# A change to a kernel

A Trainium2 kernel in raw Bass. Each change is traced through the code before it is run; then its result is given, and at the end why.

## The inputs

From the reference program:

~~~python
kernel_name = 'mk_adj_resnorm_d2_adj_512_0deb7c'
_drawn_inputs = setup_inputs
def setup_inputs(seed: int = 0):
    np.random.seed(seed)
    _w = jnp.asarray
    def _rec_inputs():
        import jax
        import jax.numpy as jnp
        _gk = jax.random.key(seed)
        x = -0.0005207 + 1.001 * jax.random.normal(jax.random.fold_in(_gk, 1), (4096, 512), jnp.float32)
        _a = jax.random.bernoulli(jax.random.fold_in(_gk, 2), 0.00195312, (4096, 4096))
        _a = jnp.logical_or(_a, jnp.swapaxes(_a, -1, -2))
        _a = jnp.logical_or(_a, jnp.eye(4096, dtype=bool))
        adj = _a.astype(jnp.int32)
        return x, adj
    x, adj = _rec_inputs()
    def _L0_gnn_setup():
        import jax, jax.numpy as jnp
        import numpy as np
        ALPHA = 0.2
        NEG_FILL = -9000000000000000.0
        key = jax.random.key(seed)
        k1, k2, k3, k4 = jax.random.split(key, 4)
        N, D, H, F = (4096, 512, 8, 64)
        h = jax.random.normal(k1, (N, D), dtype=jnp.float32)
        adj = jax.random.randint(k2, (N, N), 0, 2, dtype=jnp.int32)
        W = jax.random.normal(k3, (H, D, F), dtype=jnp.float32) * (1.0 / np.sqrt(D))
        a = jax.random.normal(k4, (H, 2 * F), dtype=jnp.float32) * 0.1
        return {'h': h, 'adj': adj, 'W': W, 'a': a}
    _L0_gnn_all = _L0_gnn_setup()
    _L0_gnn_in = {k: v for k, v in _L0_gnn_all.items() if k in ('W', 'a', )}
    del _L0_gnn_all
    def _L1_gnn_setup():
        import jax, jax.numpy as jnp
        import numpy as np
        HEAD_SIZE = 8
        QK_DIM = 512
        V_DIM = 512
        N = 4096
        ATT_DIM = QK_DIM // HEAD_SIZE
        SCALE = ATT_DIM ** (-0.5)
        NEG_FILL = jnp.float32(-9000000000000000.0)
        key = jax.random.key(seed)
        k1, k2, k3, k4 = jax.random.split(key, 4)
        x1 = jax.random.normal(k1, (N, QK_DIM), dtype=jnp.float32)
        x2 = jax.random.normal(k2, (N, QK_DIM), dtype=jnp.float32)
        v = jax.random.normal(k3, (N, V_DIM), dtype=jnp.float32)
        adj = jax.random.randint(k4, (N, N), 0, 2, dtype=jnp.int32)
        return {'x1': x1, 'x2': x2, 'v': v, 'adj': adj}
    _L1_gnn_all = _L1_gnn_setup()
    _L1_gnn_in = {k: v for k, v in _L1_gnn_all.items() if k in ('x2', 'v', )}
    del _L1_gnn_all
    return {
        "x": x,
        "adj": adj,
        "L0_gnn_W": _L0_gnn_in["W"],
        "L0_gnn_a": _L0_gnn_in["a"],
        "L1_gnn_x2": _L1_gnn_in["x2"],
        "L1_gnn_v": _L1_gnn_in["v"],
    }
def setup_inputs(seed=0):
    import zlib
    import numpy as np
    out = dict(_drawn_inputs(seed))
    spreads = {}
    factors = {}
    for name, (base, spread) in spreads.items():
        noise = np.random.default_rng([zlib.crc32(name.encode()), seed]).standard_normal(out[name].shape)
        drawn = base * np.exp(spread * noise) if base else spread * noise
        out[name] = jnp.asarray(drawn.astype(out[name].dtype))
    for name, factor in factors.items():
        out[name] = (out[name] * factor).astype(out[name].dtype)
    return out
~~~

## The kernel

This version passes the check below. Parts that the changes do not touch are left out, as marked.

~~~python
from contextlib import ExitStack
import numpy as np
import concourse.bass as bass
from concourse import mybir
P = 128
ALU = mybir.AluOpType
ACT = mybir.ActivationFunctionType
F32 = mybir.dt.float32
F16 = mybir.dt.float16
BF16 = mybir.dt.bfloat16
I32 = mybir.dt.int32
AX_X = mybir.AxisListType.X
RMAX = bass.bass_isa.ReduceOp.max
# ... lines 14 to 20 stand in the diff
LOG_W_UP = float(8 * np.log(2.0))
HALVES = ((0, 0), (1, 0), (0, 1))
def bass_gat_then_masked_attention(
    nc: bass.Bass,
    x: bass.AP,
    adj: bass.AP,
    W: bass.AP,
    a: bass.AP,
    x2: bass.AP,
    v: bass.AP,
    out: bass.AP,
):
    N, D = x.shape
    H, _, F = W.shape
    C = D // P
    NT = N // P
    SUB = 4
    IB = SUB * P
    NB = N // IB
    G = 4
    F1 = F + 1
    UW = 2 * F1
    PAIRS = NT // 2
# ... lines 44 to 49 stand in the diff
    uw_d = nc.dram_tensor("uw_scratch", (H, P, NT, 2 * UW), F16, kind="Internal").ap()
    kT_d = nc.dram_tensor("kT_scratch", (H, P, N), F16, kind="Internal").ap()
    v_d = nc.dram_tensor("v_scratch", (H, P, NT, 2 * F1), F16, kind="Internal").ap()
    src_d = nc.dram_tensor("src_scratch", (H, N), F32, kind="Internal").ap()
    x_t = x.rearrange("(t p) d -> t p d", p=P)
    x2_t = x2.rearrange("(t p) d -> t p d", p=P)
    v_t = v.rearrange("(t p) d -> t p d", p=P)
    x_b = x.rearrange("(b s p) d -> b p s d", s=SUB, p=P)
    out_b = out.rearrange("(b s p) d -> b p s d", s=SUB, p=P)
    adj_b = adj.rearrange("(b s p) j -> b p s j", s=SUB, p=P)
    with ExitStack() as whole:
        def sb(stack, name, shape, dt):
            return stack.enter_context(nc.sbuf_tensor(name, shape, dt))
        def ps(stack, name, shape, dt):
            return stack.enter_context(nc.psum_tensor(name, shape, dt))
        def sem(stack, name):
            return stack.enter_context(nc.semaphore(name))
        ident = sb(whole, "ident", [P, P], F32)
        ident16 = sb(whole, "ident16", [P, P], F16)
        identb = sb(whole, "identb", [P, P], BF16)
        maskI = sb(whole, "maskI", [P, P], BF16)
        dst_up = sb(whole, "dst_up", [P, NT, H], F32)
        pos_w = sb(whole, "pos_w", [P, NT, H], F32)
        neg_w = sb(whole, "neg_w", [P, NT, H], F32)
        kmax2 = sb(whole, "kmax2", [P, H], F32)
        adjT = sb(whole, "adjT", [P, NT, IB], BF16)
        with ExitStack() as prep:
            Wsb = sb(prep, "Wsb", [P, C, D], F32)
# ... lines 78 to 80 left out
            Wh = sb(prep, "Wh", [P, 2, C, D], F16)
            Wah = sb(prep, "Wah", [P, 2, C, 2 * H], F16)
            xT = sb(prep, "xT", [P, 2, C, N], F16)
            loads = sb(prep, "loads", [P, 2 * G * D], F32)
            x_s = loads[:, 0 : G * D].rearrange("p (k d) -> p k d", k=G)
            k_s = loads[:, G * D :].rearrange("p (k d) -> p k d", k=G)
            tw = loads[:, 0 : 4 * H * F1].rearrange("p (i h k f) -> p i h k f", i=2, h=H, k=2)
            v_s = sb(prep, "v_s", [P, G, D], F32)
            adj_i = v_s[:].bitcast(I32)
            adj_f = sb(prep, "adj_f", [P, SUB, IB], BF16)
            kk = sb(prep, "kk", [P, 2, H, 2, F], F16)
            kT_s = sb(prep, "kT_s", [P, 2, H, 2 * P], F16)
            vv = sb(prep, "vv", [P, 2, H, 2, 2 * F1], F16)
            ksq = sb(prep, "ksq", [P, D], F32)
            kn2 = sb(prep, "kn2", [P, NT, H], F32)
            fT = sb(prep, "fT", [2 * H, N], F32)
            fall = sb(prep, "fall", [P, NT, 2, H], F32)
            mx = sb(prep, "mx", [P, 2, H], F32)
            amx = sb(prep, "amx", [P, 2, H], F32)
            zz = sb(prep, "zz", [P, NT, H], F32)
            mm = sb(prep, "mm", [P, NT, H], F32)
            dd = sb(prep, "dd", [P, NT, H], F32)
            ee = sb(prep, "ee", [P, NT, H, 2], F32)
            lgs = sb(prep, "lgs", [P, 1], F32)
            uws = sb(prep, "uws", [P, 2, H, 2 * UW], F16)
            psT = [ps(prep, f"psT{i}", [P, 512], F32) for i in range(2)]
            psK = [ps(prep, f"psK{i}", [P, H, P], F16) for i in range(2)]
            psF = ps(prep, "psF", [P, 512], F32)
            psD = ps(prep, "psD", [P, NT, 2 * H], F32)
# ... lines 110 to 157 left out
            with nc.Block() as block:
                @block.sync
                def _(sp):
# ... lines 161 to 169 left out
                    with sp.Fori(0, NT // G) as g:
# ... lines 171 to 177 left out
                    sp.wait_ge(v_used, NT + G)
                    with sp.Fori(0, H) as st:
                        sp.wait_ge(m_conv, st + 1)
                        sp.dma_start(adj_i, adj_b[0:1, :, :, bass.ds(st * IB, IB)].rearrange("o p s j -> p (o s) j")).then_inc(m_in, 16)
                @block.gpsimd
                def _(pool):
                    def hold(semaphore, value):
                        pool.wait_ge(semaphore, value)
                        pool.sem_inc(pool_held, 1)
# ... lines 187 to 199 left out
                    pool.sem_inc(v_used, G)
                    pool.sem_inc(vlo, 2)
                    pool.sem_inc(m_conv, 1)
                    pool.wait_ge(v_ones, 2)
                    with pool.Fori(0, NT // G) as g:
                        for k in range(G):
                            i, half = k // 2, k % 2
                            src = v_s[:, k, :].rearrange("p (h f) -> p h f", h=H)
                            hold(v_in[k], g * 16 + 16)
                            if half == 0:
                                hold(vv_out[i], g * 16)
                            nc.gpsimd.tensor_copy(vv[:, i, :, half, 0:F], src).then_inc(vhi, 1)
                            pool.wait_ge(vhi, g * G + k + 1)
                            nc.gpsimd.tensor_tensor(
                                vv[:, i, :, half, F1 : F1 + F], src, vv[:, i, :, half, 0:F], ALU.subtract
                            ).then_inc(vlo, 1)
                            hold(vlo, g * G + k + 3)
                            pool.sem_inc(v_used, 1)
                            if half == 1:
# ... lines 219 to 229 left out
                    for i in range(2):
                        pool.wait_ge(vv_out[i], 16 * (NT // G))
                @block.vector
                def _(dve):
                    for s_, n_ in ((k_used, G), (klo, 2), (xT_sb, 2), (fT_sb, 1), (hp_used, 2), (uw_lo, 2), (m_sb, 1)):
                        dve.sem_inc(s_, n_)
# ... lines 236 to 249 left out
                    nc.vector.scalar_tensor_tensor(
                        Wh[:, 1].rearrange("p c d -> p (c d)"), Wsb[:].rearrange("p c d -> p (c d)"), W_UP,
                        Wh[:, 0].rearrange("p c d -> p (c d)"), ALU.mult, ALU.subtract,
                    ).then_inc(w_lo, 1)
                    nc.vector.scalar_tensor_tensor(
                        Wah[:, 1].rearrange("p c n -> p (c n)"), Wa[:].rearrange("p c k h -> p (c k h)"), W_UP,
                        Wah[:, 0].rearrange("p c n -> p (c n)"), ALU.mult, ALU.subtract,
                    ).then_inc(w_lo, 1)
                    with dve.Fori(0, NT // G) as g:
                        for k in range(G):
# ... lines 260 to 262 left out
                            nc.vector.tensor_tensor(
                                kk[:, i, :, 1, :], k_s[:, k, :].rearrange("p (h f) -> p h f", h=H), kk[:, i, :, 0, :], ALU.subtract
# ... lines 265 to 267 left out
                            dve.sem_inc(k_used, 1)
# ... lines 269 to 273 left out
                            nc.vector.tensor_tensor(
                                xT[:, 1, :, bass.ds((g * G + k) * P, P)], psT[i][:].rearrange("p (c n) -> p c n", c=C),
                                xT[:, 0, :, bass.ds((g * G + k) * P, P)], ALU.subtract,
# ... lines 277 to 287 left out
                    top = amx[:, 0:1, :].to_broadcast([P, NT, H])
                    nc.vector.tensor_tensor(dd[:], fall[:, :, 1, :], top, ALU.subtract).then_inc(ph, 1)
# ... lines 290 to 294 left out
                    nc.vector.tensor_tensor(pos_w[:], zz[:], mm[:], ALU.subtract).then_inc(ph, 1)
                    nc.vector.scalar_tensor_tensor(neg_w[:], zz[:], SLOPE, mm[:], ALU.mult, ALU.subtract).then_inc(ph, 1)
                    dve.wait_ge(ph_act, 2)
                    with dve.Fori(0, NT // G) as g:
                        for k in range(G):
# ... lines 300 to 314 left out
                            dve.sem_inc(hp_used, 1)
                            if k % 2 == 1:
                                half = k // 2
                                dve.wait_ge(m_ps, g * 2 + half + 1)
                                nc.vector.tensor_copy(
                                    adjT[:, bass.ds(g * 4 + half * 2, 2), :].rearrange("p t n -> p (t n)"), psM[:].rearrange("p t s n -> p (t s n)")
                                ).then_inc(m_sb, 1)
                            dve.wait_ge(uw_hi, t1)
                            nc.vector.tensor_tensor(
                                uws[:, i, :, UW : 2 * UW], tw[:, i].rearrange("p h k f -> p h (k f)"), uws[:, i, :, 0:UW], ALU.subtract
                            ).then_inc(uw_lo, 1)
                @block.scalar
                def _(act):
                    act.sem_inc(kT_sb, 2)
                    for i in range(2):
                        act.sem_inc(kT_out[i], 16)
                        act.sem_inc(uw_out[i], 16)
# ... lines 332 to 334 left out
                    with act.Fori(0, NT // G) as g:
# ... lines 336 to 354 left out
                    act.wait_ge(fT_sb, NT // G + 1)
                    act.dma_start(src_d, fT[0:H, :]).then_inc(src_out, 16)
                    act.wait_ge(ph, 3)
                    act.activation(ee[:, :, :, 0:1].rearrange("p t h o -> p t (h o)"), dd[:], ACT.Exp, bias=lgs[:]).then_inc(ph_act, 1)
                    act.activation(ee[:, :, :, 1:2].rearrange("p t h o -> p t (h o)"), dd[:], ACT.Exp, bias=lgs[:], scale=SLOPE).then_inc(ph_act, 1)
                    act.wait_ge(ph, 8)
                    act.activation(pos_w[:], pos_w[:], ACT.Exp).then_inc(ph_act, 1)
                    act.activation(neg_w[:], neg_w[:], ACT.Exp).then_inc(ph_act, 1)
                    with act.Fori(0, NT // G) as g:
# ... lines 364 to 373 left out
                    for i in range(2):
                        act.wait_ge(kT_out[i], 16 * (NT // G + 1))
                        act.wait_ge(uw_out[i], 16 * (NT // 2 + 1))
                    act.wait_ge(src_out, 16)
                @block.tensor
                def _(pe):
                    pe.sem_inc(x_used, G)
                    pe.sem_inc(kT_ps, 2)
                    pe.sem_inc(m_used, 1)
                    pe.wait_ge(ids, 5)
                    with pe.Fori(0, NT // G) as g:
                        for k in range(G):
# ... lines 386 to 398 left out
                            pe.sem_inc(x_used, 1)
# ... lines 400 to 409 left out
                    pe.wait_ge(fT_sb, NT // G + 1)
                    for t in range(NT):
                        last = nc.tensor.transpose(psD[:, t, :], fT[:, t * P : (t + 1) * P], ident[0 : 2 * H, 0 : 2 * H])
                    last.then_inc(d_ps, 1)
                    with pe.Fori(0, NT // G) as g:
                        for k in range(G):
# ... lines 416 to 424 left out
                            if k % 2 == 0:
                                half = k // 2
                                if half == 0:
                                    pe.wait_ge(m_conv, g + 2)
                                pe.wait_ge(m_sb, g * 2 + half + 1)
                                for t in range(2):
                                    for s in range(SUB):
                                        last = nc.tensor.transpose(psM[:, t, s, :], adj_f[:, s, (half * 2 + t) * P : (half * 2 + t + 1) * P], identb[:])
                                last.then_inc(m_ps, 1)
                                if half == 1:
                                    pe.wait_ge(m_ps, g * 2 + 2)
                                    pe.sem_inc(m_used, 1)
        with ExitStack() as main:
            nmT = sb(main, "nmT", [P, NT, IB], BF16)
            adj_s = sb(main, "adj_s", [P, SUB, IB], I32)
            adj_n = sb(main, "adj_n", [P, SUB, IB], BF16)
            uw = sb(main, "uw", [P, 2, NT, 2 * UW], F16)
            src_bc = sb(main, "src_bc", [P, 2, IB], F32)
            dst_h = sb(main, "dst_h", [P, 2, NT], F32)
            dst_neg = sb(main, "dst_neg", [P, 2, 2], F32)
            wall = sb(main, "wall", [P, 2, SUB, F1], F32)
            fac = sb(main, "fac", [P, 2, SUB, H], F32)
            rden = sb(main, "rden", [P, SUB], F32)
# ... lines 448 to 463 stand in the diff
            stats = sb(main, "stats", [P, SUB, 6], F32)
            mv = sb(main, "mv", [P, SUB, 2], F32)
            rstd = sb(main, "rstd", [P, SUB], F32)
            mhalf = sb(main, "mhalf", [P, SUB], F32)
            phalf = sb(main, "phalf", [P, H], F32)
            qn2 = sb(main, "qn2", [P, SUB, H], F32)
            qm = sb(main, "qm", [P, H], F32)
            qam = sb(main, "qam", [P, H], F32)
# ... lines 472 to 478 stand in the diff
            psU = [ps_all[:, 2 * i : 2 * i + 2, 0 : 2 * UW].rearrange("p b (s c) -> p b s c", s=2) for i in range(2)]
            psW = [ps_all[:, 4 + i, 0 : SUB * F1].rearrange("p (s c) -> p s c", s=SUB) for i in range(2)]
            psS = [ps_all[:, 2 * i : 2 * i + 2, :].rearrange("p b n -> p (b n)") for i in range(2)]
            psO = psW
            psA = ps_all[:, 6, :].bitcast(BF16).rearrange("p (t s n) -> p t s n", t=2, s=SUB)
            psQ = ps_all[:, 7, :].bitcast(F16).rearrange("p (k n) -> p k n", k=2)
            adj_in = sem(main, "adj_in")
            adj_free = sem(main, "adj_free")
            adjn_ready = sem(main, "adjn_ready")
            adjn_read = sem(main, "adjn_read")
            adjps_ready = sem(main, "adjps_ready")
            adjT_ready = sem(main, "adjT_ready")
            x_in2 = sem(main, "x_in2")
            x_free2 = sem(main, "x_free2")
# ... lines 493 to 499 left out
            mask_used = sem(main, "mask_used")
# ... lines 501 to 507 left out
            mid = sem(main, "mid")
            var_ready = sem(main, "var_ready")
            var_eps = sem(main, "var_eps")
            rstd_ready = sem(main, "rstd_ready")
            x1_ready = sem(main, "x1_ready")
            q_hi = sem(main, "q_hi")
            q_lo = sem(main, "q_lo")
            qn_ready = sem(main, "qn_ready")
            qn_all = sem(main, "qn_all")
            qk_ready = sem(main, "qk_ready")
            qk_root = sem(main, "qk_root")
            shift_ready = sem(main, "shift_ready")
            shh_ready = sem(main, "shh_ready")
            qps_ready = sem(main, "qps_ready")
            qT_ready = sem(main, "qT_ready")
# ... lines 523 to 532 stand in the diff
            att_out = sem(main, "att_out")
            att_chain = sem(main, "att_chain")
            last_chain = sem(main, "last_chain")
            y_ready = sem(main, "y_ready")
            out_done = sem(main, "out_done")
            consts = sem(main, "consts")
            pool_held2 = sem(main, "pool_held2")
            dve_held = sem(main, "dve_held")
            HP = H // 2
            with nc.Block() as block:
                @block.sync
                def _(sp):
                    def gat_loads(b, pair):
                        for i in range(2):
                            h = pair * 2 + i
                            sp.wait_ge(mask_used, (b * H + h + 1) * PAIRS + RING)
                            sp.dma_start(uw[:, i], uw_d[bass.ds(h, 1)].rearrange("o p t c -> p (o t) c")).then_inc(uw_in[i], 16)
                            sp.dma_start(
                                src_bc[:, i, :], src_d[bass.ds(h, 1), bass.ds(b * IB, IB)].rearrange("o n -> (o n)").partition_broadcast(P)
                            ).then_inc(src_in[i], 16)
                    def att_loads(b, nb):
                        with sp.Fori(0, HP) as hp:
                            for i in range(2):
                                h = hp * 2 + i
                                sp.wait_ge(adj_free, b * H + h + 1)
                                sp.dma_start(
                                    adj_s[:], adj_b[bass.ds(nb, 1), :, :, bass.ds(h * IB, IB)].rearrange("o p s j -> p (o s) j")
                                ).then_inc(adj_in, 16)
                                sp.wait_ge(att_head, b * H + h + 1)
                                sp.dma_start(kT[:, i, :], kT_d[bass.ds(h, 1)].rearrange("o p n -> p (o n)")).then_inc(kT_in[i], 16)
                                sp.dma_start(vs[:, i], v_d[bass.ds(h, 1)].rearrange("o p t c -> p (o t) c")).then_inc(v_in2[i], 16)
# ... lines 564 to 579 left out
                def _(pool):
                    def hold(semaphore, value):
                        pool.wait_ge(semaphore, value)
                        pool.sem_inc(pool_held2, 1)
                    nc.gpsimd.memset(mhalf[:], -0.5).then_inc(consts, 1)
                    nc.gpsimd.memset(phalf[:], 0.5).then_inc(consts, 1)
                    pool.sem_inc(adj_free, 1)
                    pool.sem_inc(x_free2, 1)
# ... lines 588 to 593 left out
                    with pool.Fori(0, NB) as b:
# ... lines 595 to 601 left out
                        hold(qn_all, b + 1)
                        nc.gpsimd.tensor_tensor(qk2[:], qam[:], kmax2[:], ALU.mult).then_inc(qk_ready, 1)
                        hold(qk_ready, b + 1)
                        nc.gpsimd.tensor_tensor(qk2[:], qk2[:], phalf[:], ALU.pow).then_inc(qk_root, 1)
                        with pool.Fori(0, H) as st:
                            done = b * H + st
                            hold(adj_in, done * 16 + 16)
                            hold(adjn_read, done + 1)
                            nc.gpsimd.tensor_scalar(adj_n[:], adj_s[:], 0.0, None, ALU.is_gt).then_inc(adjn_ready, 1)
                            hold(adjn_ready, done + 1)
                            pool.sem_inc(adj_free, 1)
                        rstd_step(b * 2 + 1)
                def neg_count(p):
                    return p // 2
                def step_slot(p):
# ... lines 617 to 623 stand in the diff
                            pe.wait_ge(adjn_ready, done + 1)
                        pe.wait_ge(adjT_ready, 2 * H + done * 2 + half + 1)
                        for t in range(2):
                            for s in range(SUB):
                                last = nc.tensor.transpose(psA[:, t, s, :], adj_n[:, s, (half * 2 + t) * P : (half * 2 + t + 1) * P], identb[:])
                        last.then_inc(adjps_ready, 1)
                        if half == 1:
                            pe.wait_ge(adjps_ready, done * 2 + 2)
                            pe.sem_inc(adjn_read, 1)
                    def q_step(b, h):
                        pe.wait_ge(qT_ready, b * H + h + 1)
                        for kind in range(2):
                            for s in range(SUB):
                                last = nc.tensor.transpose(
                                    psQ[:, kind, s * P : (s + 1) * P],
                                    qq[:, s, bass.ds(h, 1), kind : kind + 2, :].rearrange("p o k f -> p (o k f)"),
                                    ident16[:],
                                )
                        last.then_inc(qps_ready, 1)
                    def head_ready(b, pair, i):
                        pe.wait_ge(kT_in[i], (b * HP + pair) * 16 + 16)
# ... lines 645 to 651 stand in the diff
                            jt = 2 * g + t
                            dst = psS[g % 2][:, t * IB : (t + 1) * IB]
                            for kind in range(2):
                                nc.tensor.matmul(dst, kT[:, i, jt * P : (jt + 1) * P], qT[:, i, kind, :], start=(kind == 0), stop=False)
                            last = nc.tensor.matmul(dst, maskI[:], nmT[:, jt, :], start=False, stop=True)
                        last.then_inc(s_ready, 1)
                    def weigh(b, pair, i, g):
                        pe.wait_ge(plo_done, (b * H + pair * 2 + i) * GROUPS + g + 1 + 2)
                        for t in range(2):
# ... lines 661 to 670 stand in the diff
                        for i in range(2):
                            h = pair * 2 + i
                            hb = b * H + h
                            final = last_pair and i == 1
                            pe.wait_ge(att_out, hb + 1)
                            for g in range(GROUPS):
                                if g + 2 < GROUPS:
                                    scores(b, pair, i, g + 2)
                                elif not final:
                                    after = (pair, 1) if i == 0 else (pair + 1, 0)
                                    if g + 2 == GROUPS:
                                        head_ready(b, *after)
                                    scores(b, *after, g + 2 - GROUPS)
                                weigh(b, pair, i, g)
                                if g == 3:
                                    adj_half(hb, 0)
                                if g == 7:
# ... lines 688 to 694 stand in the diff
                            for i in range(2):
                                hb = b * H + hp * 2 + i
                                pe.wait_ge(uw_in[i], (b * HP + hp) * 16 + 16)
                                pe.wait_ge(gat_out, hb + 1)
                                for p in range(PAIRS):
                                    split = p % 2 == 1
                                    pe.wait_ge(mpos_made, hb * PAIRS + p + 1 + 3)
                                    for t in range(2):
                                        for s in range(SUB):
                                            at = slice(t * IB + s * P, t * IB + (s + 1) * P)
                                            cols = F1 if split else UW
                                            for half in range(2):
                                                last = nc.tensor.matmul(
                                                    psU[i][:, s // 2, s % 2, 0:cols], mpos[:, p % RING, at],
                                                    uw[:, i, 2 * p + t, half * UW : half * UW + cols],
                                                    start=(p == 0 and t == 0 and s % 2 == 0 and half == 0), stop=(p == PAIRS - 1), skip_group_check=True,
# ... lines 711 to 713 left out
                                    for t in range(2):
                                        for s in range(SUB):
                                            at = slice(t * IB + s * P, t * IB + (s + 1) * P)
                                            rest = mneg[:, p % RING, at] if split else adjT[:, 2 * p + t, s * P : (s + 1) * P]
                                            for half in range(2):
                                                last = nc.tensor.matmul(
                                                    psW[i][:, s, :], rest, uw[:, i, 2 * p + t, half * UW + F1 : half * UW + 2 * F1],
                                                    start=(p == 0 and t == 0 and s == 0 and half == 0), stop=(p == PAIRS - 1), skip_group_check=True,
                                                )
                                    last.then_inc(mask_used, 1)
                        pe.wait_ge(q_lo, b + 1)
                        q_step(b, 0)
                        head_ready(b, 0, 0)
                        scores(b, 0, 0, 0)
                        scores(b, 0, 0, 1)
                        with pe.Fori(0, HP - 1) as hp:
                            att_pair(b, hp, False)
# ... lines 731 to 737 stand in the diff
                        act.wait_ge(mask_used, (hb + 3) * PAIRS + RING)
                        act.wait_ge(gat_out, hb + 1)
                        act.activation(wall[:, i], psW[i], ACT.Copy).then_inc(wall_ready, 1)
                    def elu_part(b, h):
                        act.wait_ge(gat_out, b * H + h + 1 + 2)
                        act.wait_ge(elu_chain, (b * H + h) * 2 + 2)
                        act.activation(elu[:], O[:, :, bass.ds(h * F, F)], ACT.Exp).then_inc(elu_exp, 1)
                    def dst_load(b, h, i):
                        act.activation(dst_h[:, i, :], dst_up[:, :, bass.ds(h, 1)].rearrange("p t o -> p (t o)"), ACT.Copy).then_inc(dst_ready, 1)
                        act.activation(
                            dst_neg[:, i, :], dst_up[:, 2 * DIRECT : 2 * DIRECT + 2, bass.ds(h, 1)].rearrange("p t o -> p (t o)"), ACT.Copy, scale=-1.0 / STEP_UP
                        ).then_inc(dst_ready, 1)
                    def gat_steps(b, h, i, pair, after, last_head=False):
                        hb = b * H + h
                        act.wait_ge(dst_ready, hb * 2 + 2)
                        act.wait_ge(src_in[i], (b * HP + pair) * 16 + 16)
                        for p in range(PAIRS):
                            if p != DIRECT:
                                act.wait_ge(mpos_made, hb * PAIRS + p + 1)
                                for t in range(2):
                                    last = act.activation(
                                        steps[:, step_slot(p), t, :], src_bc[:, i, :], ACT.Relu, bias=dst_h[:, i, 2 * p + t : 2 * p + t + 1], scale=STEP_UP
                                    )
                                last.then_inc(step_ready, 1)
                            if after and p == 5:
                                wall_copy(b, h - 1, 1 - i)
                            if after and p == 13:
                                elu_part(b, h - 1)
                            if p == 14 and not last_head:
                                dst_load(b, h + 1, 1 - i)
                    def q_copy(b, h, i):
                        act.wait_ge(qps_ready, b * H + h + 1)
                        act.activation(qT[:, i], psQ[:], ACT.Copy).then_inc(qT_ready, 1)
                    def att_pair(b, pair, last_pair):
                        for i in range(2):
                            h = pair * 2 + i
                            hb = b * H + h
                            act.activation(shift_h[:, i, :], shift[:, bass.ds(h, 1)], ACT.Copy).then_inc(shh_ready, 1)
                            act.wait_ge(shh_ready, hb + 1)
# ... lines 777 to 791 stand in the diff
                        dst_load(b, 0, 0)
                        gat_steps(b, 0, 0, 0, False)
                        with act.Fori(0, HP - 1) as hp:
                            gat_steps(b, hp * 2 + 1, 1, hp, True)
                            gat_steps(b, hp * 2 + 2, 0, hp + 1, True)
                        gat_steps(b, H - 1, 1, HP - 1, True, last_head=True)
                        wall_copy(b, H - 1, 1)
                        elu_part(b, H - 1)
                        for s in range(SUB):
                            act.wait_ge(x1_ready, b * SUB + s + 1)
                            for k in (0, 2):
                                act.activation(qq[:, s, :, k, :], X[:, s, :].rearrange("p (h f) -> p h f", h=H), ACT.Copy, scale=SCALE).then_inc(q_hi, 1)
                        q_copy(b, 0, 0)
                        act.wait_ge(shift_ready, b + 1)
                        with act.Fori(0, HP - 1) as hp:
                            att_pair(b, hp, False)
                        att_pair(b, HP - 1, True)
                @block.vector
                def _(dve):
                    for s_, n_ in ((adjT_ready, 2 * H + 1), (gat_out, 2), (att_out, 2), (plo_done, 2), (out_done, 16), (mpos_made, 3), (elu_chain, 2)):
                        dve.sem_inc(s_, n_)
                    def gat_finish(b, h, i):
                        hb = b * H + h
                        a_pos = fac[:, 0, :, bass.ds(h, 1)].to_broadcast([P, SUB, F1])
                        a_neg = fac[:, 1, :, bass.ds(h, 1)].to_broadcast([P, SUB, F1])
                        def read_sums():
                            dve.wait_ge(wall_ready, hb + 1)
                            for bank in range(2):
                                rows = slice(2 * bank, 2 * bank + 2)
                                nc.vector.tensor_tensor(t1_[:, rows, :], wall[:, i, rows, :], psU[i][:, bank, :, F1:UW], ALU.subtract).then_inc(gat_chain, 1)
                                nc.vector.tensor_tensor(t2_[:, rows, :], psU[i][:, bank, :, 0:F1], a_pos[:, rows, :], ALU.mult).then_inc(gat_chain, 1)
                        def weigh_neg():
                            dve.wait_ge(gat_chain, hb * 7 + 4)
                            nc.vector.tensor_tensor(t1_[:], t1_[:], a_neg, ALU.mult).then_inc(gat_chain, 1)
                        def add():
                            dve.wait_ge(gat_chain, hb * 7 + 5)
                            nc.vector.tensor_tensor(t1_[:], t1_[:], t2_[:], ALU.add).then_inc(gat_chain, 1)
                        def invert():
                            dve.wait_ge(gat_chain, hb * 7 + 6)
                            nc.vector.reciprocal(rden[:], t1_[:, :, F]).then_inc(gat_chain, 1)
                        def divide():
                            dve.wait_ge(gat_chain, hb * 7 + 7)
                            dve.wait_ge(out_done, b * 16 + 16)
                            nc.vector.tensor_tensor(
                                O[:, :, bass.ds(h * F, F)], t1_[:, :, 0:F], rden[:].unsqueeze(2).to_broadcast([P, SUB, F]), ALU.mult
                            ).then_inc(gat_out, 1)
                        return [read_sums, weigh_neg, add, invert, divide]
                    def elu_add(b, h):
                        hb = b * H + h
                        at = bass.ds(h * F, F)
                        dve.wait_ge(elu_exp, hb + 1)
                        dve.wait_ge(x_less1, b + 1)
                        nc.vector.scalar_tensor_tensor(elu[:], elu[:], 1.0, X[:, :, at], ALU.min, ALU.add).then_inc(elu_chain, 1)
                        dve.wait_ge(elu_chain, hb * 2 + 1 + 2)
                        nc.vector.scalar_tensor_tensor(X[:, :, at], O[:, :, at], 0.0, elu[:], ALU.max, ALU.add).then_inc(elu_chain, 1)
                    def att_finish(b, h, i):
                        hb = b * H + h
                        dve.wait_ge(att_head, hb + 1 + 2)
                        nc.vector.reciprocal(rden[:], psO[i][:, :, F]).then_inc(att_chain, 1)
                        dve.wait_ge(att_chain, hb * 2 + 1)
                        nc.vector.tensor_tensor(
                            O[:, :, bass.ds(h * F, F)], psO[i][:, :, 0:F], rden[:].unsqueeze(2).to_broadcast([P, SUB, F]), ALU.mult
                        ).then_inc(att_chain, 1)
                        dve.wait_ge(att_chain, hb * 2 + 2)
                        dve.sem_inc(att_out, 1)
                    def norm_stats(rows, chain, base):
# ... lines 858 to 860 left out
                        dve.sem_inc(dve_held, 1)
# ... lines 862 to 864 left out
                        dve.sem_inc(var_ready, 1)
                    def gat_masks(b, h, i, pair, hooks):
                        hb = b * H + h
                        dve.wait_ge(src_in[i], (b * HP + pair) * 16 + 16)
                        for p in range(PAIRS):
                            if p in hooks:
                                hooks[p]()
                            dve.wait_ge(mask_used, hb * PAIRS + p + 1 + 2 * PAIRS)
                            if p == DIRECT:
                                dve.wait_ge(dst_ready, hb * 2 + 2)
                                for t in range(2):
                                    last = nc.vector.scalar_tensor_tensor(
                                        mpos[:, p % RING, t * IB : (t + 1) * IB], src_bc[:, i, :], dst_neg[:, i, t : t + 1], adjT[:, 2 * p + t, :],
# ... lines 878 to 880 left out
                            else:
                                dve.wait_ge(step_ready, hb * (PAIRS - 1) + p - (p > DIRECT) + 1)
                                nc.vector.tensor_tensor(
                                    mpos[:, p % RING, :], steps[:, step_slot(p)].rearrange("p t n -> p (t n)"), edges(p), ALU.min
                                ).then_inc(mpos_made, 1)
                            if p % 2 == 0 and p > 0:
                                others(hb, p - 1)
                        others(hb, PAIRS - 1)
                    def edges(p):
                        return adjT[:, 2 * p : 2 * p + 2, :].rearrange("p t n -> p (t n)")
                    def others(hb, p):
                        dve.wait_ge(mpos_made, hb * PAIRS + p + 1 + 3)
                        nc.vector.tensor_tensor(mneg[:, p % RING, :], edges(p), mpos[:, p % RING, :], ALU.subtract).then_inc(mneg_made, 1)
                    def finish_hooks(b, h, i):
                        hooks = {6 + n: finish for n, finish in enumerate(gat_finish(b, h, i))}
                        hooks[15] = lambda: elu_add(b, h)
                        return hooks
                    def first_head(b, hooks):
                        for k, w in ((0, pos_w), (1, neg_w)):
# ... lines 900 to 906 stand in the diff
                        for g in range(GROUPS):
# ... lines 908 to 921 stand in the diff
                                    nc.vector.tensor_copy(
                                        adjT[:, bass.ds(h * 4 + half * 2, 2), :].rearrange("p t n -> p (t n)"), psA.rearrange("p t s n -> p (t s n)")
                                    ).then_inc(adjT_ready, 1)
                    def not_allowed(part):
                        rows = slice(part * NT // 4, (part + 1) * NT // 4)
                        nc.vector.tensor_scalar(
                            nmT[:, rows, :].rearrange("p t n -> p (t n)"), adjT[:, rows, :].rearrange("p t n -> p (t n)"), -1.0, 1.0, ALU.mult, ALU.add
                        ).then_inc(nm_ready, 1)
                    def after_first_head(b):
                        with dve.Fori(0, HP - 1) as hp:
                            gat_masks(b, hp * 2 + 1, 1, hp, finish_hooks(b, hp * 2, 0))
                            gat_masks(b, hp * 2 + 2, 0, hp + 1, finish_hooks(b, hp * 2 + 1, 1))
                        gat_masks(b, H - 1, 1, HP - 1, finish_hooks(b, H - 2, 0))
                        not_allowed(0)
# ... lines 936 to 942 left out
                        for s in range(SUB):
                            nc.vector.tensor_scalar(
                                X[:, s, :], X[:, s, :], mv[:, s, 0:1], rstd[:, s : s + 1], ALU.subtract, ALU.mult
                            ).then_inc(x1_ready, 1)
                        for s in range(SUB):
                            dve.wait_ge(q_hi, (b * SUB + s) * 2 + 2)
                            last = nc.vector.scalar_tensor_tensor(
                                qq[:, s, :, 1, :], X[:, s, :].rearrange("p (h f) -> p h f", h=H), SCALE, qq[:, s, :, 0, :], ALU.mult, ALU.subtract
                            )
                        last.then_inc(q_lo, 1)
                        nc.vector.tensor_tensor(Ef, Xf, Xf, ALU.mult).then_inc(mid, 1)
                        dve.wait_ge(mid, b * 10 + 9)
                        nc.vector.tensor_reduce(
                            qn2[:].rearrange("p s h -> p (s h)"), Ef.rearrange("p (n f) -> p n f", f=F), AX_X, ALU.add
# ... lines 957 to 961 left out
                        nc.vector.tensor_scalar(shift[:], qk2[:], -SCALE * 1.0001, LOG_ATT_SCALE, ALU.mult, ALU.add).then_inc(shift_ready, 1)
# ... lines 963 to 968 left out
                    def last_sum(b):
# ... lines 970 to 972 left out
                        dve.sem_inc(x_free2, 1)
                    def last_stats(b):
                        norm_stats(O, last_chain, b * 9 + 1)
                    def last_scale(b):
                        dve.wait_ge(rstd_ready, b * 2 + 2)
                        for s in range(SUB):
                            last = nc.vector.tensor_scalar(O[:, s, :], O[:, s, :], mv[:, s, 0:1], rstd[:, s : s + 1], ALU.subtract, ALU.mult)
# ... lines 980 to 989 left out
def kernel(**inputs):
# ... lines 991 to 996 left out
    for name in _INS:
        arr = _np.ascontiguousarray(inputs[name])
        arrays[f"in_{name}_dram"] = arr
        args.append(nc.dram_tensor(f"in_{name}_dram", arr.shape, _mybir.dt.from_np(arr.dtype), kind="ExternalInput").ap())
# ... lines 1001 to 1005 left out
~~~

## The check

Each version is built for the chip and then run in the instruction-level simulator with its race detector on. The run must end, and the outputs must be finite and agree with the reference within bounds. A version can fail by a data race, a semaphore race, a deadlock, NaN or inf, wrong values, a read of memory that it has not written, or a refusal by the build. The simulator fills memory that was never written with NaN and refuses most reads of bytes that still belong to an earlier tile.

## Change 1, to the kernel above

~~~diff
--- before.py
+++ after.py
@@ -14,7 +14,7 @@
 SLOPE = 0.2
 EPS = 1e-5
 LOG_GAT_SCALE = float(10 * np.log(2.0))
-LOG_ATT_SCALE = float(15 * np.log(2.0))
+LOG_ATT_SCALE = float(21 * np.log(2.0))
 MASKED = -float(2.0**100)
 W_UP = 256.0
 STEP_UP = float(2.0**40)
@@ -44,6 +44,7 @@
     SPLIT = PAIRS // 2
     DIRECT = PAIRS - 2
     RING = 4
+    ERING = 4
     GROUPS = NT // 2
     SCALE = float(F) ** -0.5
     assert D == H * F and F == 64 and N % IB == 0 and H % 2 == 0 and NT == 32
@@ -448,16 +449,16 @@
             elu = sb(main, "elu", [P, SUB, F], F32)
             X = sb(main, "X", [P, SUB, D], F32)
             O = sb(main, "O", [P, SUB, D], F32)
-            E = sb(main, "E", [P, 2, 1024], F32)
+            E = sb(main, "E", [P, ERING, 1024], F32)
             qq = sb(main, "qq", [P, SUB, H, 3, F], F16)
             masks = qq[:].rearrange("p s h k f -> p (s h k f)").bitcast(BF16)
             mpos = masks[:, 0 : RING * 2 * IB].rearrange("p (r n) -> p r n", r=RING)
             steps = sb(main, "steps", [P, 3, 2, IB], BF16)
             mneg = E[:].rearrange("p a b -> p (a b)").bitcast(BF16)[:, 0 : RING * 2 * IB].rearrange("p (r n) -> p r n", r=RING)
             qT = sb(main, "qT", [P, 2, 2, IB], F16)
-            phi = sb(main, "phi", [P, 2, 1024], F16)
+            t1s = sb(main, "t1s", [P, SUB, F1], F32)
             plo = sb(main, "plo", [P, 2, 1024], F16)
-            t1_ = phi[:].rearrange("p i n -> p (i n)").bitcast(F32)[:, 0 : SUB * F1].rearrange("p (s f) -> p s f", s=SUB)
+            t1_ = t1s[:]
             t2_ = plo[:].rearrange("p i n -> p (i n)").bitcast(F32)[:, 0 : SUB * F1].rearrange("p (s f) -> p s f", s=SUB)
             kT = sb(main, "kT", [P, 2, N], F16)
             vs = sb(main, "vs", [P, 2, NT, 2 * F1], F16)
@@ -472,7 +473,9 @@
             qk2 = sb(main, "qk2", [P, H], F32)
             shift = sb(main, "shift", [P, H], F32)
             shift_h = sb(main, "shift_h", [P, 2, 1], F32)
-            Ef = E[:].rearrange("p a b -> p (a b)")
+            Eall = E[:].rearrange("p r n -> p (r n)")
+            Ef = Eall[:, 0 : SUB * D]
+            Ehi = Eall.bitcast(BF16).rearrange("p (r n k) -> p r n k", r=ERING, k=2)[:, :, :, 1]
             Xf = X[:].rearrange("p s d -> p (s d)")
             Of = O[:].rearrange("p s d -> p (s d)")
             ps_all = ps(main, "ps_all", [P, 8, 512], F32)
@@ -523,10 +526,7 @@
             kT_in = [sem(main, f"kT_in{i}") for i in range(2)]
             v_in2 = [sem(main, f"v_in2{i}") for i in range(2)]
             s_ready = sem(main, "s_ready")
-            s_free = sem(main, "s_free")
             e_ready = sem(main, "e_ready")
-            phi_ready = sem(main, "phi_ready")
-            phi_dve = sem(main, "phi_dve")
             plo_done = sem(main, "plo_done")
             pv_done = sem(main, "pv_done")
             att_head = sem(main, "att_head")
@@ -617,7 +617,7 @@
                     return (p - (p > DIRECT)) % 3
                 @block.tensor
                 def _(pe):
-                    for s_, n_ in ((mask_used, 2 * PAIRS + RING), (adjn_read, 1), (att_head, 2), (pv_done, 2)):
+                    for s_, n_ in ((mask_used, 2 * PAIRS + RING), (adjn_read, 1), (att_head, 2), (pv_done, ERING), (e_ready, 2)):
                         pe.sem_inc(s_, n_)
                     def adj_half(done, half):
                         if half == 0:
@@ -645,7 +645,7 @@
                         pe.wait_ge(v_in2[i], (b * HP + pair) * 16 + 16)
                         pe.wait_ge(qT_ready, b * H + pair * 2 + i + 2)
                     def scores(b, pair, i, g):
-                        pe.wait_ge(s_free, (b * H + pair * 2 + i) * GROUPS + g + 1)
+                        pe.wait_ge(e_ready, (b * H + pair * 2 + i) * GROUPS + g + 1)
                         if g % 4 == 0:
                             pe.wait_ge(nm_ready, b * 4 + g // 4 + 1)
                         for t in range(2):
@@ -661,10 +661,10 @@
                             jt = 2 * g + t
                             for s in range(SUB):
                                 at = slice(t * IB + s * P, t * IB + (s + 1) * P)
-                                for w, half in ((phi, 0), (phi, 1), (plo, 0)):
+                                for w, half in ((Ehi[:, g % ERING, at], 0), (Ehi[:, g % ERING, at], 1), (plo[:, g % 2, at], 0)):
                                     last = nc.tensor.matmul(
-                                        psO[i][:, s, :], w[:, g % 2, at], vs[:, i, jt, half * F1 : (half + 1) * F1],
-                                        start=(jt == 0 and s == 0 and w is phi and half == 0), stop=(jt == NT - 1), skip_group_check=True,
+                                        psO[i][:, s, :], w, vs[:, i, jt, half * F1 : (half + 1) * F1],
+                                        start=(jt == 0 and s == 0 and w.dtype == BF16 and half == 0), stop=(jt == NT - 1), skip_group_check=True,
                                     )
                         last.then_inc(pv_done, 1)
                     def att_pair(b, pair, last_pair):
@@ -688,7 +688,7 @@
                                     adj_half(hb, 1)
                                 if g == 8 and not final:
                                     q_step(b, h + 1)
-                            pe.wait_ge(pv_done, hb * GROUPS + GROUPS + 2)
+                            pe.wait_ge(pv_done, hb * GROUPS + GROUPS + ERING)
                             pe.sem_inc(att_head, 1)
                     with pe.Fori(0, NB) as b:
                         with pe.Fori(0, HP) as hp:
@@ -731,7 +731,7 @@
                         att_pair(b, HP - 1, True)
                 @block.scalar
                 def _(act):
-                    for s_, n_ in ((s_free, 2), (qT_ready, 1)):
+                    for s_, n_ in ((qT_ready, 1),):
                         act.sem_inc(s_, n_)
                     def wall_copy(b, h, i):
                         hb = b * H + h
@@ -777,15 +777,8 @@
                             for g in range(GROUPS):
                                 n = hb * GROUPS + g
                                 act.wait_ge(s_ready, n + 1)
-                                act.wait_ge(plo_done, n + 1)
-                                act.activation(E[:, g % 2, :], psS[g % 2], ACT.Exp, bias=shift_h[:, i, :]).then_inc(e_ready, 1)
-                                if g % 2 == 1:
-                                    act.wait_ge(pv_done, n + 1)
-                                    act.activation(phi[:, 1, :], psS[1], ACT.Exp, bias=shift_h[:, i, :]).then_inc(phi_ready, 1)
-                                    act.wait_ge(phi_ready, hb * (GROUPS // 2) + g // 2 + 1)
-                                else:
-                                    act.wait_ge(e_ready, n + 1)
-                                act.sem_inc(s_free, 1)
+                                act.wait_ge(pv_done, n + 1)
+                                act.activation(E[:, g % ERING, :], psS[g % 2], ACT.Exp, bias=shift_h[:, i, :]).then_inc(e_ready, 1)
                                 if g == 10 and not (last_pair and i == 1):
                                     q_copy(b, h + 1, 1 - i)
                     with act.Fori(0, NB) as b:
@@ -900,7 +893,7 @@
                             nc.vector.tensor_copy(fac[:, k], w[:, bass.ds(b * SUB, SUB), :]).then_inc(fac_ready, 1)
                         dve.wait_ge(fac_ready, b * 2 + 2)
                         dve.wait_ge(adjT_ready, (b + 1) * 2 * H + 1)
-                        dve.wait_ge(plo_done, b * H * GROUPS + 2)
+                        dve.wait_ge(pv_done, b * H * GROUPS + ERING)
                         gat_masks(b, 0, 0, 0, hooks)
                     def att_groups(b, h, i, finish_before):
                         hb = b * H + h
@@ -908,14 +901,9 @@
                             n = hb * GROUPS + g
                             if g == 3 and finish_before:
                                 att_finish(b, h - 1, 1 - i)
-                            dve.wait_ge(e_ready, n + 1)
-                            if g % 2 == 0:
-                                dve.wait_ge(pv_done, n + 1)
-                                nc.vector.tensor_copy(phi[:, 0, :], E[:, 0, :]).then_inc(phi_dve, 1)
-                                dve.wait_ge(phi_dve, hb * (GROUPS // 2) + g // 2 + 1)
-                            else:
-                                dve.wait_ge(phi_ready, hb * (GROUPS // 2) + g // 2 + 1)
-                            nc.vector.tensor_tensor(plo[:, g % 2, :], E[:, g % 2, :], phi[:, g % 2, :], ALU.subtract).then_inc(plo_done, 1)
+                            dve.wait_ge(e_ready, n + 1 + 2)
+                            dve.wait_ge(pv_done, n + 1 + ERING - 2)
+                            nc.vector.tensor_tensor(plo[:, g % 2, :], E[:, g % ERING, :], Ehi[:, g % ERING, :], ALU.subtract).then_inc(plo_done, 1)
                             for half, turn in ((0, 5), (1, 9)):
                                 if g == turn:
                                     dve.wait_ge(adjps_ready, hb * 2 + half + 1)
~~~

### Trace

1. The diff, in order.
 - `LOG_ATT_SCALE` goes from 15 ln 2 to 21 ln 2. `ERING = 4` is new.
 - `E` goes from [P, 2, 1024] to [P, ERING, 1024] F32. `phi` is dropped, `t1s` [P, SUB, F1] F32 is added, and `t1_` is now `t1s[:]`.
 - `Ef` is the first 2048 columns of `Eall`. `Ehi` is the upper bf16 half of each fp32 word of E.
 - `s_free`, `phi_ready` and `phi_dve` are gone. PE seeds `pv_done` with 4 and `e_ready` with 2.
 - `scores` waits on `e_ready`. `weigh` takes `Ehi` as its weights, with start chosen by `w.dtype == BF16`. The head end waits for `pv_done` + ERING.
 - ACT has one Exp per group into `E[:, g % ERING]`, behind `pv_done`.
 - DVE `first_head` waits on `pv_done`. `att_groups` subtracts `Ehi` from E into `plo`.

2. Scale. Does any value leave fp16? `shift` subtracts a norm product, built from `qam` and `kmax2`, times SCALE * 1.0001, so E is meant to stay at or below 2^21. The upper half of an fp32 word is bf16 by truncation, 7 stored mantissa bits. The residual for E in [2^20, 2^21) is below 2^13, and at 2^21 it is at most 2^14. Both lie under fp16's 65504. bf16 holds E's whole range, and the ones column carries the same scale into the divisor. That closes.

3. Views. `Eall` is 4096 fp32, or 8192 bf16, which is 4 * 1024 * 2. Index k = 1 is the high half in little-endian order. `Ehi` starts 2 bytes into a word, and the Trainium skill's SBUF page allows any multiple of the element size. `Ef` keeps 2048 columns, as `Xf` has. `mneg` needs 4096 bf16, so slots 0 and 1 only.

4. Operands of `weigh`. The weights are [128, 128] bf16 at step 2, against fp16 `vs`. Mixing bf16 weights with fp16 moving data already happens in `mpos` against `uw`. Start is true only for jt = 0, s = 0, `Ehi`, half 0, exactly one matmul per `psO` bank; `plo` is F16 and so yields false. The DVE subtract has two SBUF inputs from partition 0. Legal.

5. PSUM slots. With n = hb * 16 + g, `scores` waits `e_ready` >= n + 1 with a seed of 2. At n = 0 and 1 the seed alone serves. At n = 2 it needs 3, so Exp 0 is done and psS[0] is free. At n = 1023 it needs 1024, so Exp 1021 is done. DVE no longer reads psS, so nothing else holds it.

6. E slots. ACT waits `pv_done` >= n + 1 with a seed of 4. n = 0 to 3 pass, n = 4 needs weigh 0, and n = 127 needs weigh 123. Does DVE's read of the slot also finish first? Weigh n - 4 itself waited `plo_done` >= (n - 4) + 1 + 2, which is subtract n - 4. So yes.

7. `plo` slots. DVE waits `e_ready` >= n + 3, which is Exp n, and `pv_done` >= n + 3, which is weigh n - 2. At n = 0, 3 <= 4 passes; at n = 2, weigh 0 must be done. Weigh n gets its E data through `plo_done`, which follows `e_ready`.

8. Deadlock. PE issues scores g + 2, which needs Exp g, then weigh g, which needs subtract g. Exp g needs only weigh g - 4, and subtract g only weigh g - 2. No ring of waits appears. The seeds for `e_ready` precede PE's first `scores`, and ACT cannot increment before `s_ready`.

9. Phase changes. Next block: `first_head` waits `pv_done` >= b * 128 + 4, meaning every earlier weigh is done, before `mneg` rewrites E and `t2_` rewrites `plo`. In the attention phase, ACT waits `shift_ready`, which follows DVE's use of `Ef`. `t1s` is written in `read_sums` before `weigh_neg` reads it behind `gat_chain`. At a head's end, `pv_done` >= hb * 16 + 20 covers all 16 weighs plus the seed.

10. Space, in bytes per partition, since E doubles. Outer stack: ident 512, ident16 256, identb 256, maskI 256, `dst_up`, `pos_w` and `neg_w` 1024 each, kmax2 32, adjT 32768. Sum 37152.

11. Main stack, running total.
 - nmT 32768, adj_s 8192 and adj_n 4096 give 45056.
 - uw 2 * 32 * 260 * 2 = 33280 gives 78336.
 - src_bc 4096, dst_h 256, dst_neg 16, wall 2080, fac 256 and rden 16 give 85056.
 - elu 1024, X 8192 and O 8192 give 102464.
 - E 16384 gives 118848.
 - qq 12288, steps 6144 and qT 4096 give 141376.
 - t1s 1040 and plo 4096 give 146512.
 - kT 16384 and vs 16640 give 179536.
 - The small ones, stats 96, mv 32, rstd 16, mhalf 16, phalf 32, qn2 128, qm, qam, qk2 and shift 32 each, shift_h 8, come to 456 and give 179992.

12. Both stacks are live together: 37152 + 179992 = 217144. The Trainium skill's SBUF page gives 224 KiB active less a 16 KiB DMA-descriptor scratch, about 208 KiB usable, which is 212992. The sum is 4152 over. Is the limit misjudged? The earlier version is smaller by 8192 (E) + 1040 (t1s) - 4096 (phi) = 5136, so it totals 212008, 984 below that limit. The two agree: the old code, with `t1_` laid over `phi` and the masks over `qq`, fits with under 1 KiB to spare. No printed allocation shrinks otherwise, and the `prep` stack is closed before `main` opens, so nothing there offsets the growth.

13. Weighing. The waits of the new ring hold in every trip traced, and values stay in range. The one fault found is certain on every schedule and comes before any run: the allocations of `main` exceed usable SBUF by about 4 KiB. The doubt left is whether the builder reserves the full 16 KiB scratch here. The forecast is that the build refuses the kernel for lack of space.

Verdict before the run: the build refuses it (chance of passing: 24 in 100).

### Result

The version was refused by the build.

~~~text
AssertionError: ran out of SBUF while allocating tensor vs (dt.float16[128, 2, 32, 130]); need 16640B, have 12736B (base=216608, top=229344)
  line 991, in kernel: bass_gat_then_masked_attention(nc, *args)
  line 464, in bass_gat_then_masked_attention: vs = sb(main, "vs", [P, 2, NT, 2 * F1], F16)
  line 63, in sb: return stack.enter_context(nc.sbuf_tensor(name, shape, dt))
~~~

## Trying a fix

Step 12 found this overrun. The allocator stops at `vs`: it needs 16640 bytes and has 12736, so 3904 are missing, before the small tiles. A repair keeps `ERING` at 4 and lets `qT` share GAT-only `steps`, and `t1_` share `plo` beside `t2_`.

~~~diff
--- before.py
+++ after.py
@@ -456,8 +456,7 @@
             steps = sb(main, "steps", [P, 3, 2, IB], BF16)
             mneg = E[:].rearrange("p a b -> p (a b)").bitcast(BF16)[:, 0 : RING * 2 * IB].rearrange("p (r n) -> p r n", r=RING)
-            qT = sb(main, "qT", [P, 2, 2, IB], F16)
-            t1s = sb(main, "t1s", [P, SUB, F1], F32)
+            qT = steps[:].bitcast(F16)[:, 0:2]
             plo = sb(main, "plo", [P, 2, 1024], F16)
-            t1_ = t1s[:]
+            t1_ = plo[:].rearrange("p i n -> p (i n)").bitcast(F32)[:, SUB * F1 : 2 * SUB * F1].rearrange("p (s f) -> p s f", s=SUB)
             t2_ = plo[:].rearrange("p i n -> p (i n)").bitcast(F32)[:, 0 : SUB * F1].rearrange("p (s f) -> p s f", s=SUB)
             kT = sb(main, "kT", [P, 2, N], F16)
~~~

Removing `qT` (4096) and `t1s` (1040) cancels the 5136 bytes of growth, so the total returns to the passing kernel's. The risk is aliasing: ACT refills `steps` only after `s_ready` for the last scores, and writes `qT` only after `x1_ready`, past DVE's reads. `t1_` has `t2_`'s guard, the `pv_done` wait in `first_head`. The new E ring and its strided bf16 weights have not yet run, which leaves some doubt. Chance of passing: 77 in 100.

The patched version passed the check.

The run confirms that the lines fit and that both overlays pass the check; it tested the hunks together, so neither is proven alone, and the patched version was not run on a chip. The patch cures the fault for the check. It adds no wait and keeps the four-slot ring, but gives up separate storage for `qT` and the change's own `t1s`.

## Why change 1 failed

A tensor must fit between the allocator's base and top; that rule alone decides the case. The 16 KiB DMA-descriptor scratch of the Trainium skill's SBUF page is taken out of the same 224 KiB. Before the change the lines were protected by a two-slot `E` and by `t1_` having no bytes of its own: it was a view of `phi`, as `t2_` is of `plo`.

On a chip. The build refuses this version, so no program exists and nothing reaches a chip.

The trace in hindsight. Steps 10 to 12 decided it, and the error settles step 13's doubt about the scratch. Step 12's margins are 208 bytes too generous: the base holds 176 that the printed lines do not explain, and the top lies 32 below 224 KiB. So the overrun is at least 4360 bytes, not 4152, and the earlier version had at most 776 spare, not 984. Step 5 is false in "DVE no longer reads psS, so nothing else holds it": the removed lines had DVE reading `E`, not `psS`, and `psU` covers the same four banks. Step 8 is false in "Exp g needs only weigh g - 4, and subtract g only weigh g - 2": ACT also waits `s_ready` (n + 1), and DVE also waits `e_ready` (n + 3). Step 3 gives no source for its byte order; the patched version keeps the same `Ehi`, and its run bears the order out. The patched version also keeps the ring waits of steps 5 to 9, and its run found no race or deadlock in them.

To carry over. When a change adds SBUF bytes, by a deeper ring or by a new tensor, add every live tensor per partition, plus the 16 KiB scratch, and compare with 224 KiB before tracing the new waits. If the room is then found by letting two buffers share bytes, check that the first writer of each waits for the last reader of the other.
